# A change to a kernel

A Trainium2 kernel in Tile for eight cores. Each change is traced through the code before it is run; then its result is given, and at the end why.

## The inputs

From the reference program:

~~~python
kernel_name = 'mk_metaformer_d1_conv_nhwc768_r4_23c597'
~~~

The reference program's inputs, by name, type and shape, before any split over the cores:

~~~text
x: bfloat16 [2, 48, 48, 192]
L0_conv_registers: bfloat16 [16, 192]
L0_conv_qkv_w: bfloat16 [576, 192]
L0_conv_qkv_b: bfloat16 [576]
L0_conv_out_w: bfloat16 [192, 192]
L0_conv_out_b: bfloat16 [192]
L0_ffn_gate_w: bfloat16 [16, 192]
L0_ffn_w1: bfloat16 [16, 512, 192]
L0_ffn_w2: bfloat16 [16, 192, 512]
L0_ffn_w3: bfloat16 [16, 512, 192]
L0_ffn_sw1: bfloat16 [1024, 192]
L0_ffn_sw2: bfloat16 [192, 1024]
L0_ffn_sw3: bfloat16 [1024, 192]
~~~

## The kernel

This version passes the check below.

~~~python
import numpy as np
import ml_dtypes
import concourse.bass as bass
import concourse.tile as tile
from concourse import mybir
from concourse.kernels.custom_comms.mesh import tile_mesh_allgather_device
BF = mybir.dt.bfloat16
F16 = mybir.dt.float16
F32 = mybir.dt.float32
I32 = mybir.dt.int32
U32 = mybir.dt.uint32
U16 = mybir.dt.uint16
ACT = mybir.ActivationFunctionType
ALU = mybir.AluOpType
AX = mybir.AxisListType
PSUM = bass.MemoryType.PSUM
DRAM = bass.MemoryType.DRAM
CS = [0, 7, 14, 21, 28, 35, 41]
QR = [(0, 10), (4, 17), (11, 24), (18, 31), (25, 38), (32, 44), (38, 48)]
QOFF = [0, 120, 276, 432, 588, 744, 888]
NEG = -1.0e30
GC = [0, 10, 20, 30, 38, 48]
TS = [120, 120, 120, 96, 120]
TB = [0, 120, 240, 360, 456, 576]
CAP = 128
def input_shard_spec():
    return {}
def _consts():
    b = np.zeros((32, 1008), np.float32)
    for t in range(7):
        q0, q1 = QR[t]
        nq = q1 - q0
        blk = np.zeros((32, 12, nq), np.float32)
        for r in range(12):
            blk[r, r, :] = 1.0
        for i in range(7):
            kc = CS[t] + i
            for q in range(q0, q1):
                s = min(max(q - 3, 0), 41)
                ok = s <= kc <= s + 6 and not (t == 5 and kc == 41)
                blk[12 + i, :, q - q0] = 0.0 if ok else NEG
        b[:, QOFF[t]:QOFF[t] + 12 * nq] = blk.reshape(32, -1)
    mb = np.tile(b, (4, 1))
    mk = np.zeros((8, 32, 18, 7), np.float32)
    for p in range(8):
        for r in range(12):
            fq = 12 * p + r
            img, pos = divmod(fq, 48)
            s = min(max(pos - 3, 0), 41)
            for f in range(18):
                fk = 12 * p - 3 + f
                ok = 0 <= fk < 96 and fk // 48 == img and s <= fk % 48 <= s + 6
                mk[p, r, f, :] = 0.0 if ok else NEG
        for i in range(7):
            mk[p, 12 + i, :, i] = 1.0
        mk[p, 19] = 1.0
    mk = np.tile(mk.reshape(8, 32, 126), (1, 4, 1)).reshape(8 * 128, 126)
    ident = np.eye(128, dtype=np.float32)
    ir = np.zeros((128, 2, 192), np.float32)
    ir[:, 0, 0:128] = np.eye(128)
    for p in range(64, 128):
        ir[p, 1, 64 + p] = 1.0
    tri = np.triu(np.ones((128, 128), np.float32), 1)
    ones = np.ones((128, 128), np.float32)
    row = np.arange(128)
    cm = np.zeros((128, 4, 32), np.float32)
    cmk = np.zeros((128, 4, 16), np.float32)
    for j in range(4):
        cm[(row // 16) % 4 == j, j, :] = 1.0
        cmk[row // 32 == j, j, :] = 1.0
    cst = np.concatenate([ident, ir.reshape(128, 384), tri, ones, cm.reshape(128, 128), cmk.reshape(128, 64)], 1)
    bf = lambda a: np.ascontiguousarray(a).astype(ml_dtypes.bfloat16)
    return bf(mb), bf(mk), bf(cst)
def kernel(tc, ins, outs):
    nc = tc.nc
    v, s, g, pe, sp = nc.vector, nc.scalar, nc.gpsimd, nc.tensor, nc.sync
    x = ins["x"].rearrange("b h w d -> (b h w) d")
    qkv_w, qkv_b = ins["L0_conv_qkv_w"], ins["L0_conv_qkv_b"]
    regs, out_w, out_b = ins["L0_conv_registers"], ins["L0_conv_out_w"], ins["L0_conv_out_b"]
    gate_w = ins["L0_ffn_gate_w"]
    w1 = ins["L0_ffn_w1"].rearrange("e i d -> (e i) d")
    w3 = ins["L0_ffn_w3"].rearrange("e i d -> (e i) d")
    w2 = ins["L0_ffn_w2"].rearrange("e d i -> (e d) i")
    sw1, sw3, sw2 = ins["L0_ffn_sw1"], ins["L0_ffn_sw3"], ins["L0_ffn_sw2"]
    out = outs[0].rearrange("b h w d -> (b h w) d")
    mb_np, mk_np, cst_np = _consts()
    mb_d, mk_d, cst_d = (nc.inline_tensor(mb_np, name="c_mb"), nc.inline_tensor(mk_np, name="c_mk"),
                         nc.inline_tensor(cst_np, name="c_cst"))
    from contextlib import ExitStack
    with ExitStack() as es:
        W = es.enter_context(tc.sbuf_pool(name="wts", bufs=1))
        D = es.enter_context(tc.tile_pool(name="dr", bufs=1, space=DRAM))
        R = es.enter_context(tc.sbuf_pool(name="rot", bufs=2))
        P = es.enter_context(tc.tile_pool(name="ps", bufs=1, space=PSUM))
        ea = es.enter_context(ExitStack())
        A = ea.enter_context(tc.sbuf_pool(name="att", bufs=1, reuse_waits="tile"))
        pid = nc.partition_id()
        top = (12 * pid - 3 * ((pid + 7) >> 3)) * 48
        bot = (12 * pid + 12 - 3 * ((pid + 1) >> 3)) * 48
        top = top.with_bounds(min_val=0, max_val=4608 - 144)
        bot = bot.with_bounds(min_val=0, max_val=4608 - 144)
        own = pid * 576
        NB = {"s": 4, "m": 1, "o": 3}
        def ps(name, tag, dt=F32, n=512):
            return P.tile([128, n], dt, name=name, tag=tag, bufs=NB[tag])
        PEO = mybir.EngineType.PE
        es.enter_context(tc.manual_schedule(engines={mybir.EngineType.SP}))
        man = es.enter_context(ExitStack())
        man.enter_context(tc.manual_schedule(engines={PEO}))
        s.preload_act_table_set("natural_log_exp_and_others")
        xh = A.tile([108, 8, 192], BF, name="xh")
        s.dma_start(out=xh[18:90], in_=x[bass.ds(own, 576), :].rearrange("(p t) d -> p t d", t=8))
        def tr(dst, src):
            o = dst if len(dst.shape) == 3 else dst.rearrange("p (a f) -> p a f", a=1)
            sp.dma_start_transpose(out=o, in_=src)
        wq = A.tile([128, 2, 576], BF, name="wq")
        sp.dma_start(out=xh[0:18], in_=x[bass.ds(top, 144), :].rearrange("(p t) d -> p t d", t=8))
        sp.dma_start(out=xh[90:108], in_=x[bass.ds(bot, 144), :].rearrange("(p t) d -> p t d", t=8))
        tr(wq[:, 0, :], qkv_w[:, 0:128])
        tr(wq[:, 1, :], qkv_w[:, 64:192])
        cst = W.tile([128, 960], BF, name="cst")
        ident = cst[:, 0:128]
        ires = cst[:, 128:512].rearrange("p (a d) -> p a d", a=2)
        tri = cst[:, 512:640]
        ones = cst[:, 640:768]
        cm = cst[:, 768:896].rearrange("p (j e) -> p j e", j=4)
        cmk = cst[:, 896:960].rearrange("p (j e) -> p j e", j=4)
        g.dma_start(out=wq[96:97, 0, :], in_=qkv_b.rearrange("(a n) -> a n", a=1))
        g.dma_start(out=cst[:], in_=cst_d[:, :])
        mk = A.tile([128, 126], BF, name="mk")
        g.dma_start(out=mk[:], in_=mk_d[bass.ds(pid * 128, 128), :])
        mb = A.tile([128, 1008], BF, name="mb")
        g.dma_start(out=mb[:], in_=mb_d[:, :])
        rg = A.tile([128, 2, 16], BF, name="rg")
        tr(rg[:, 0, :], regs[:, 0:128])
        tr(rg[:, 1, :], regs[:, 64:192])
        gw = W.tile([128, 2, 16], BF, name="gw")
        xr = A.tile([128, 2, 576], BF, name="xr")
        wo = A.tile([96, 2, 192], BF, name="wo")
        s.dma_start(out=wo[:], in_=out_w.rearrange("(a p) d -> p a d", a=2))
        tr(xr[:, 0, :], x[bass.ds(own, 576), 0:128])
        tr(xr[:, 1, :], x[bass.ds(own, 576), 64:192])
        tr(gw[:, 0, :], gate_w[:, 0:128])
        tr(gw[:, 1, :], gate_w[:, 64:192])
        sw1t = W.tile([128, 2, 1024], BF, name="sw1t")
        sw3t = W.tile([128, 2, 1024], BF, name="sw3t")
        sw2t = W.tile([128, 8, 192], BF, name="sw2t")
        for a, c0 in ((0, 0), (1, 64)):
            tr(sw1t[:, a, :], sw1[:, c0:c0 + 128])
            tr(sw3t[:, a, :], sw3[:, c0:c0 + 128])
        tr(sw2t[:], sw2[:, :])
        w1t, w3t, w2t = [], [], []
        def ld_w(c):
            t1 = W.tile([128, 2, 2048], BF, name=f"w1t{c}")
            t3 = W.tile([128, 2, 2048], BF, name=f"w3t{c}")
            t2 = W.tile([128, 4, 768], BF, name=f"w2t{c}")
            for a, c0 in ((0, 0), (1, 64)):
                tr(t1[:, a, :], w1[c * 2048:(c + 1) * 2048, c0:c0 + 128])
                tr(t3[:, a, :], w3[c * 2048:(c + 1) * 2048, c0:c0 + 128])
            tr(t2[:], w2[c * 768:(c + 1) * 768, :])
            w1t.append(t1)
            w3t.append(t3)
            w2t.append(t2)
        ld_w(0)
        ld_w(1)
        ld_w(2)
        eps1 = W.tile([128, 2], F32, name="eps1")
        v.memset(eps1[:, 0:1], 1e-6)
        v.memset(eps1[:, 1:2], 1e-5)
        mhalf = W.tile([128, 1], F32, name="mhalf")
        v.memset(mhalf[:], -0.5)
        xn = A.tile([108, 8, 320], BF, name="xn")
        xnv = xn[:].rearrange("p t (a w) -> p t a w", a=2)
        v.memset(xn[:, :, 96:160], 0.0)
        v.memset(xn[:, :, 96:97], 1.0)
        wqk = A.tile([128, 2, 24, 32], BF, name="wqk")
        g.memset(wqk[:], 0.0)
        vv = A.tile([126, 7, 12, 32], BF, name="vv")
        g.memset(vv[:, :, :, 16:32], 1.0)
        kreg = A.tile([128, 4, 128], BF, name="kreg")
        g.memset(kreg[:], 0.0)
        vreg = A.tile([128, 3, 128], BF, name="vreg")
        g.memset(vreg[:], 0.0)
        rgp = A.tile([128, 2, 8, 16], BF, name="rgp")
        g.memset(rgp[:], 0.0)
        mt = [A.tile([128, 384], BF, name=f"mt{i}") for i in range(2)]
        for m_ in mt:
            g.memset(m_[:], 1.0)
        wop = A.tile([96, 2, 12, 32], BF, name="wop")
        g.memset(wop[:], 0.0)
        xn2 = W.tile([128, 5, 320], BF, name="xn2")
        xn2v = xn2[:].rearrange("p t (a w) -> p t a w", a=2)
        g.memset(xn2[:, :, 96:160], 0.0)
        io16 = W.tile([128, 16], F32, name="io16")
        g.iota(io16[:], pattern=[[1, 16]], base=0, channel_multiplier=0, allow_small_or_imprecise_dtypes=True)
        slid = W.tile([128, 16], F32, name="slid")
        g.iota(slid[:], pattern=[[128, 16]], base=0, channel_multiplier=1, allow_small_or_imprecise_dtypes=True)
        iob = W.tile([1, 16], BF, name="iob")
        g.iota(iob[:], pattern=[[128, 16]], base=0, channel_multiplier=0, allow_small_or_imprecise_dtypes=True)
        lim = W.tile([128, 16], F32, name="lim")
        g.iota(lim[:], pattern=[[128, 16]], base=128, channel_multiplier=0, allow_small_or_imprecise_dtypes=True)
        iot = W.tile([128, 576], F16, name="iot")
        g.iota(iot[:], pattern=[[1, 576]], base=0, channel_multiplier=0, allow_small_or_imprecise_dtypes=True)
        meta = xn2[:, :, 256:264].bitcast(F32)
        for i in range(5):
            g.iota(meta[:, i, 0:1], pattern=[[0, 1]], base=TB[i], channel_multiplier=1, allow_small_or_imprecise_dtypes=True)
        zt = A.tile([128, 2112], BF, name="zt")
        g.memset(zt[:], 0.0)
        xs = D.tile([2048, 264], U16, name="xs")
        st = A.tile([108, 8, 6], F32, name="st")
        mv = A.tile([108, 8, 2], F32, name="mv")
        rs = A.tile([108, 8], F32, name="rs")
        for t in range(8):
            v.bn_stats(out=st[:, t, :], in_=xh[:, t, :])
        for t in range(8):
            v.bn_aggr(out=mv[:, t, :], in_=st[:, t, :])
        s.activation(out=rs[:], in_=mv[:, :, 1], func=ACT.Ln, bias=eps1[0:108, 0:1])
        s.activation(out=rs[:], in_=rs[:], func=ACT.Exp, scale=-0.5)
        nb = A.tile([108, 8], F32, name="nb")
        v.scalar_tensor_tensor(out=nb[:], in0=mv[:, :, 0], scalar=-1.0, in1=rs[:], op0=ALU.mult, op1=ALU.mult)
        for t in range(8):
            o, i = xnv[:, t, :, 0:96], xh[:, t, :].rearrange("p (a d) -> p a d", a=2)
            if t in (5, 6, 7):
                s.activation(out=o, in_=i, func=ACT.Identity, scale=rs[:, t:t + 1], bias=nb[:, t:t + 1])
            else:
                v.tensor_scalar(out=o, in0=i, scalar1=mv[:, t, 0:1], scalar2=rs[:, t:t + 1], op0=ALU.subtract, op1=ALU.mult)
        wz = A.tile([128, 512], BF, name="wz")
        v.memset(wz[:], 0.0)
        def warm(n):
            pw = ps("pw", "m")
            for _ in range(n):
                pe.matmul(pw[:], lhsT=wz[:, 0:128], rhs=wz[:], start=True, stop=True, skip_group_check=True)
        warm(27)
        v.tensor_copy(wqk[32:64, 1, :, 0:16], wq[32:64, 1, 0:384].rearrange("p (h e) -> p h e", e=16))
        v.tensor_copy(wqk[64:128, 1, :, 0:16], wq[64:128, 1, 0:384].rearrange("p (h e) -> p h e", e=16))
        v.tensor_copy(wqk[0:97, 0, :, 0:16], wq[0:97, 0, 0:384].rearrange("p (h e) -> p h e", e=16))
        xf = A.tile([128, 2, 864], BF, name="xf")
        xk = A.tile([128, 2, 7, 126], BF, name="xk")
        pts = [ps(f"xt{a}", "s", BF, 1024) for a in range(2)]
        for t in range(8):
            for a in range(2):
                pe.transpose(pts[a][:, t * 108:(t + 1) * 108], xn[:, t, a * 128:(a + 1) * 128] if a == 0 else xn[:, t, 128:256],
                             ident[0:108, 0:108])
        warm(10)
        for a in range(2):
            o = xf[:, a, :].rearrange("p (q t) -> p q t", t=8)
            i = pts[a][:, 0:864].rearrange("p (t q) -> p q t", t=8)
            (v.tensor_copy if a == 0 else s.copy)(o, i)
        for a in range(2):
            f = xf[:, a, :].rearrange("p (f c) -> p f c", c=48)
            eng = (v, s)[a]
            cp = v.tensor_copy
            v.tensor_copy(xk[:, a, 0:6, :].rearrange("p t (f c) -> p t f c", c=7), f[:, :, 0:42].rearrange("p f (t c) -> p t f c", c=7))
            cp(xk[:, a, 6, :].rearrange("p (f c) -> p f c", c=7), f[:, :, 41:48])
        qT = A.tile([128, 3, 576], BF, name="qT")
        kT = A.tile([128, 3, 7, 126], BF, name="kT")
        ne = 0
        def ev(o, i):
            nonlocal ne
            ne += 1
            (v.tensor_copy if ne % 2 or ne > 10 else s.copy)(o, i)
        def wl(a, h0):
            return wqk[:, a, h0:h0 + 4, :].rearrange("p h e -> p (h e)")
        def do_q(gg, h):
            pq = ps("pq", "o")
            for a in range(2):
                pe.matmul(pq[:, 0:288], lhsT=wl(a, gg * 4), rhs=xf[:, a, 144 + h * 288:144 + h * 288 + 288],
                          start=(a == 0), stop=(a == 1))
            ev(qT[:, gg, h * 288:(h + 1) * 288], pq[:, 0:288])
        def do_k(gg, t0, t1):
            pk = ps("pk", "o")
            n = (t1 - t0) * 126
            for a in range(2):
                pe.matmul(pk[:, 0:n], lhsT=wl(a, 12 + gg * 4), rhs=xk[:, a, t0:t1, :].rearrange("p t n -> p (t n)"),
                          start=(a == 0), stop=(a == 1))
            ev(kT[:, gg, t0:t1, :].rearrange("p t n -> p (t n)"), pk[:, 0:n])
        def do_v(t):
            pv = ps("pv", "o")
            for a in range(2):
                pe.matmul(pv[0:126, 0:192], lhsT=xk[:, a, t, :], rhs=wq[:, a, 384:576], start=(a == 0), stop=(a == 1))
            v.tensor_copy(vv[:, t, :, 0:16], pv[0:126, 0:192].rearrange("p (h e) -> p h e", e=16))
        preg = A.tile([128, 2, 576], BF, name="preg")
        g.memset(preg[64:128, 1, :], 0.0)
        def do_kreg():
            v.memset(rg[96:97, 0, :], 1.0)
            pr = ps("pr", "m")
            for gg in range(3):
                for a in range(2):
                    pe.matmul(pr[:, gg * 16:gg * 16 + 16], lhsT=wl(a, 12 + gg * 4), rhs=rg[:, a, :],
                              start=(a == 0), stop=(a == 1))
            kv = kreg[:].rearrange("p a b -> p (a b)")
            for gg in range(3):
                v.tensor_tensor(out=kv[:, gg * 192:gg * 192 + 64].rearrange("p (j r) -> p j r", j=4),
                                in0=pr[:, gg * 16:gg * 16 + 16].unsqueeze(1).broadcast_to([128, 4, 16]), in1=cmk, op=ALU.mult)
        def do_vreg():
            for lo, hi, a in ((0, 97, 0), (32, 64, 1), (64, 128, 1)):
                g.tensor_copy(rgp[lo:hi, a, :, :], rg[lo:hi, a, :].unsqueeze(1).broadcast_to([hi - lo, 8, 16]))
            pr2 = ps("pr2", "m")
            for a in range(2):
                pe.matmul(pr2[:, 0:192], lhsT=rgp[:, a, :, :].rearrange("p j r -> p (j r)"), rhs=wq[:, a, 384:576],
                          start=(a == 0), stop=(a == 1))
            for gg in range(3):
                q = slice(64, 128) if gg == 1 else slice(0, 64)
                o = vreg[q, gg, :].rearrange("p (j e) -> p j e", j=4)
                v.tensor_tensor(out=o[:, :, 0:16], in0=pr2[q, gg * 64:gg * 64 + 64].rearrange("p (j e) -> p j e", j=4),
                                in1=cm[q, :, 0:16], op=ALU.mult)
                g.tensor_copy(o[:, :, 16:32], cm[q, :, 16:32])
        def do_sreg(pr_, h):
            p2 = ps("p2", "o")
            m = 128 if pr_ == 0 else 64
            ks = (0, 1) if pr_ == 0 else (3,)
            for sl_ in ks:
                gg = 2 if sl_ == 3 else sl_
                pe.matmul(p2[0:m, 0:288], lhsT=kreg[:, sl_, 0:m], rhs=qT[:, gg, h * 288:(h + 1) * 288],
                          start=(sl_ == ks[0]), stop=(sl_ == ks[-1]))
            s.activation(out=preg[0:m, pr_, h * 288:(h + 1) * 288], in_=p2[0:m, 0:288], func=ACT.Exp, scale=0.25)
        woT = W.tile([128, 3, 192], BF, name="woT")
        def do_wo():
            g.tensor_copy(wop[:, :, :, 0:16], wo[:].rearrange("p a (h e) -> p a h e", e=16))
            po = ps("po", "m", BF, 1024)
            for gg in range(3):
                for a in range(2):
                    pe.transpose(po[:, gg * 192 + a * 96:gg * 192 + a * 96 + 96],
                                 wop[:, a, gg * 4:gg * 4 + 4, :].rearrange("p h e -> p (h e)"), ident[0:96, 0:96])
            v.tensor_copy(woT[:].rearrange("p g d -> p (g d)"), po[:, 0:576])
            g.dma_start(out=woT[16:17, 0, :], in_=out_b.rearrange("(a n) -> a n", a=1))
        oT = [W.tile([128, 384], BF, name=f"oT{a}") for a in range(5)]
        rr = W.tile([128, 5, 12], F32, name="rr")
        obank, closed = {}, {}
        def after(b, a):
            tc.add_manual_dep(b.ins, a.ins.name,
                              mybir.DependencyInfo(mybir.DependencyClass.NoSync, mybir.DependencyReason.DATA),
                              reason="order")
        qv = qT[:].rearrange("p g (r c) -> p g r c", c=48)
        prv = preg[:].rearrange("p g (r c) -> p g r c", c=48)
        shuf = [16 + i % 16 for i in range(32)]
        def open_q(a):
            ob = ps("ob", "o")
            obank[a] = ob
            w, n = GC[a + 1] - GC[a], TS[a]
            for gg in range(3):
                pe.matmul(ob[:, gg * n:(gg + 1) * n].rearrange("p (r c) -> p r c", c=w), lhsT=vreg[:, gg, :],
                          rhs=prv[:, gg // 2, :, GC[a]:GC[a + 1]], start=(gg == 0), stop=False, skip_group_check=True)
            if 3 * n % 32:
                pe.matmul(ob[:, 3 * n:3 * n + 24], lhsT=vreg[:, 0, :], rhs=preg[:, 0, 0:24], start=False, stop=False,
                          skip_group_check=True)
        def close_q(a):
            ob = obank[a]
            nb = (3 * TS[a] + 31) // 32
            n = nb * 32
            b3 = lambda t_: t_.rearrange("p (b r) -> p b r", r=32)
            d = R.tile([128, 384], F32, name="d", tag="d")
            v.transpose(out=d[:, 0:n], in_=ob[:, 0:n])
            v.reciprocal(rr[:, a, 0:nb], b3(d[:, 0:n])[:, :, 16])
            m_ = mt[a % 2]
            v.tensor_tensor(out=b3(m_[:, 0:n])[:, :, 0:16], in0=b3(d[:, 0:n])[:, :, 0:16],
                            in1=rr[:, a, 0:nb].unsqueeze(2).broadcast_to([128, nb, 16]), op=ALU.mult)
            closed[a] = v.transpose(out=oT[a][:, 0:n], in_=m_[:, 0:n])
        pbuf, lastexp = {}, {}
        def scores(t, pair):
            q0, q1 = QR[t]
            nq = q1 - q0
            n = 12 * nq
            js = (0, 1) if pair == 0 else (2, 3)
            sb = {j: ps("sc", "s") for j in js}
            for j in js:
                sl = slice(32 * j, 32 * j + 32)
                pe.matmul(sb[j][0:126, 0:3 * n].rearrange("p (g n) -> p g n", g=3), lhsT=mk[sl, :],
                          rhs=mb[sl, QOFF[t]:QOFF[t] + n].unsqueeze(1).broadcast_to([32, 3, n]), start=True, stop=False,
                          skip_group_check=True, tile_position=(32 * j, 0))
            for gg in range(3):
                for j in js:
                    sl = slice(32 * j, 32 * j + 32)
                    pe.matmul(sb[j][0:126, gg * n:(gg + 1) * n].rearrange("p (r c) -> p r c", c=nq),
                              lhsT=kT[sl, gg, t, :], rhs=qv[sl, gg, :, q0:q1], start=False, stop=(gg == 2),
                              skip_group_check=True, tile_position=(32 * j, 0))
            for j in js:
                p = R.tile([126, 468], BF, name="p", tag="p", bufs=10)
                lastexp[0] = s.activation(out=p[:, 0:3 * n], in_=sb[j][0:126, 0:3 * n], func=ACT.Exp, scale=0.25)
                pbuf[t, j] = p
        last = {0: 1, 1: 3, 2: 4, 3: 5, 4: 6}
        def av(t):
            q0, q1 = QR[t]
            nq = q1 - q0
            n = 12 * nq
            ov = [(a, max(q0, GC[a]), min(q1, GC[a + 1])) for a in range(5)]
            ov = [(a, c0, c1) for a, c0, c1 in ov if c0 < c1]
            for a, c0, c1 in ov:
                if a not in obank:
                    open_q(a)
            for a, c0, c1 in ov:
                w, m = GC[a + 1] - GC[a], TS[a]
                for gg in range(3):
                    for j in range(4):
                        pe.matmul(obank[a][32 * j:32 * j + 32, gg * m:(gg + 1) * m]
                                  .rearrange("p (r c) -> p r c", c=w)[:, :, c0 - GC[a]:c1 - GC[a]],
                                  lhsT=vv[:, t, gg * 4 + j, :],
                                  rhs=pbuf[t, j][:, gg * n:(gg + 1) * n].rearrange("p (r c) -> p r c", c=nq)[:, :, c0 - q0:c1 - q0],
                                  start=False, stop=False, skip_group_check=True, tile_position=(0, 32 * j))
            for a in range(5):
                if last[a] == t:
                    close_q(a)
        xrq = W.tile([128, 2, 576], BF, name="xrq")
        def do_xrq():
            for a in range(2):
                for q in range(5):
                    g.tensor_copy(xrq[:, a, TB[q]:TB[q + 1]].rearrange("p (r c) -> p r c", r=12),
                                  xr[:, a, :].rearrange("p (r c) -> p r c", c=48)[:, :, GC[q]:GC[q + 1]])
        xrf = xrq
        ts = [W.tile([128, 192], F32, name=f"ts{i}") for i in range(5)]
        xT2 = W.tile([128, 2, 576], BF, name="xT2")
        sel = [W.tile([128, 16], BF, name=f"sel{i}") for i in range(5)]
        scs = []
        pows, later = {}, []
        slots = xn2[:, :, 262:266].bitcast(F32)
        def post(i, late):
            k = TS[i]
            bank = ps("post", "m" if i < 2 else "o")
            rt = lambda nm, shp, dt=F32: W.tile(shp, dt, name=f"{nm}{i}")
            pp = bank
            for gg in range(3):
                pe.matmul(pp[0:k, 0:192], lhsT=oT[i][:, gg * k:(gg + 1) * k], rhs=woT[:, gg, :], start=(gg == 0), stop=False)
            for a in range(2):
                pe.matmul(pp[0:k, 0:192], lhsT=xrf[:, a, TB[i]:TB[i + 1]], rhs=ires[:, a, :], start=False, stop=(a == 1))
            st2, mv2, rs2 = rt("st2", [128, 6]), rt("mv2", [128, 2]), rt("rs2", [128, 1])
            v.bn_stats(out=st2[0:k], in_=pp[0:k, 0:192])
            v.bn_aggr(out=mv2[0:k], in_=st2[0:k])
            v.tensor_scalar(out=rs2[0:k], in0=mv2[0:k, 1:2], scalar1=1e-5, scalar2=None, op0=ALU.add)
            pows[i] = g.tensor_tensor(out=rs2[0:k], in0=rs2[0:k], in1=mhalf[0:k], op=ALU.pow)
            (s.copy if late else v.tensor_copy)(ts[i][0:k], pp[0:k, 0:192])
            v.tensor_scalar(out=xn2v[0:k, i, :, 0:96], in0=ts[i][0:k].rearrange("p (a d) -> p a d", a=2),
                            scalar1=mv2[0:k, 0:1], scalar2=rs2[0:k], op0=ALU.subtract, op1=ALU.mult)
            yield
            px = bank[:].bitcast(BF)[:, 384:640]
            for a in range(2):
                pe.transpose(px[:, a * 128:a * 128 + k], xn2[0:k, i, a * 128:a * 128 + 128], ident[0:k, 0:k])
            (s.copy if late else v.tensor_copy)(xT2[:, :, TB[i]:TB[i + 1]], px.rearrange("p (a n) -> p a n", a=2)[:, :, 0:k])
            yield
            pg = bank[:, 320:336]
            for a in range(2):
                pe.matmul(pg[0:k, 0:16], lhsT=xT2[:, a, TB[i]:TB[i + 1]], rhs=gw[:, a, :], start=(a == 0), stop=(a == 1))
            m8, i8 = rt("m8", [128, 8]), rt("i8", [128, 8], U32)
            s12 = rt("s12", [128, 2, 16], BF)
            nm, ex = rt("nm", [128, 1]), rt("ex", [128, 17])
            lg = pg[0:k, 0:16]
            v.max(out=m8[0:k], in_=lg)
            v.max_index(out=i8[0:k], in_max=m8[0:k], in_values=lg)
            v.tensor_tensor(out=s12[0:k], in0=io16[0:k].unsqueeze(1).broadcast_to([k, 2, 16]),
                            in1=i8[0:k, 0:2].unsqueeze(2).broadcast_to([k, 2, 16]), op=ALU.is_equal)
            v.tensor_tensor(out=sel[i][0:k], in0=s12[0:k, 0, :], in1=s12[0:k, 1, :], op=ALU.add)
            v.tensor_scalar(out=nm[0:k], in0=m8[0:k, 0:1], scalar1=(-0.5 if late else -1.0), scalar2=None, op0=ALU.mult)
            sm, r2 = meta[0:k, i, 1:2], meta[0:k, i, 2:3]
            if late:
                after(s.activation(out=ex[0:k, 0:16], in_=lg, func=ACT.Tanh, scale=0.5, bias=nm[0:k]), lastexp[0])
                after(s.activation(out=ex[0:k, 16:17], in_=m8[0:k, 1:2], func=ACT.Tanh, scale=0.5, bias=nm[0:k]), lastexp[0])
            else:
                s.activation(out=ex[0:k, 0:16], in_=lg, func=ACT.Exp, bias=nm[0:k], accum_out=sm)
                lastexp[1] = s.activation(out=ex[0:k, 16:17], in_=m8[0:k, 1:2], func=ACT.Exp, bias=nm[0:k])
            yield
            prk = bank[:, 336:352]
            pe.matmul(prk[0:k, 0:16], lhsT=ones[0:1, 0:k], rhs=iob[:], start=True, stop=False)
            for i2 in range(i):
                pe.matmul(prk[0:k, 0:16], lhsT=ones[0:TS[i2], 0:k], rhs=sel[i2][0:TS[i2]], start=False, stop=False)
            pe.matmul(prk[0:k, 0:16], lhsT=tri[0:k, 0:k], rhs=sel[i][0:k], start=False, stop=True)
            ov, rk, sli, jk = rt("ov", [128, 16]), rt("rk", [128, 16]), rt("sli", [128, 2], I32), rt("jk", [128, 16])
            v.tensor_tensor(out=ov[0:k], in0=prk[0:k, 0:16], in1=lim[0:k], op=ALU.is_ge)
            v.scalar_tensor_tensor(out=rk[0:k], in0=ov[0:k], scalar=65536.0, in1=prk[0:k, 0:16], op0=ALU.mult, op1=ALU.add)
            for h in range(2):
                v.scalar_tensor_tensor(out=jk[0:k], in0=s12[0:k, h, :], scalar=1.0, in1=rk[0:k], op0=ALU.mult, op1=ALU.mult,
                                       accum_out=slots[0:k, i, h:h + 1])
            v.tensor_copy(sli[0:k], slots[0:k, i, :])
            if late:
                v.tensor_scalar(out=ex[0:k], in0=ex[0:k], scalar1=-1.0, scalar2=1.0, op0=ALU.mult, op1=ALU.add)
                v.reciprocal(ex[0:k, 0:16], ex[0:k, 0:16])
                v.reciprocal(r2, ex[0:k, 16:17])
                v.tensor_reduce(out=sm, in_=ex[0:k, 0:16], axis=AX.X, op=ALU.add)
            else:
                v.tensor_scalar(out=sm, in0=sm, scalar1=0.5, scalar2=8.0, op0=ALU.mult, op1=ALU.add)
                v.tensor_scalar(out=r2, in0=ex[0:k, 16:17], scalar1=0.5, scalar2=0.5, op0=ALU.mult, op1=ALU.add)
            for h in range(2):
                sc = g.indirect_dma_start(out=xs[:], out_offset=bass.IndirectOffsetOnAxis(ap=sli[0:k, h:h + 1], axis=0),
                                          in_=xn2[0:k, i, 0:264].bitcast(U16), in_offset=None, bounds_check=2047, oob_is_err=False)
                later.append((i, sc))
                for o in scs:
                    tc.declare_no_dep(sc.ins, o.ins, reason="distinct rows")
                scs.append(sc)
            yield
        active = []
        def slot():
            for p in list(active):
                try:
                    next(p)
                except StopIteration:
                    active.remove(p)
        for gg in range(3):
            for h in range(2):
                do_q(gg, h)
        for gg in range(3):
            do_k(gg, 0, 4)
        scores(0, 0)
        do_kreg()
        scores(0, 1)
        do_v(0)
        do_v(1)
        for gg in range(3):
            do_k(gg, 4, 7)
        scores(1, 0)
        do_vreg()
        for h in range(2):
            do_sreg(0, h)
        do_v(2)
        for h in range(2):
            do_sreg(1, h)
        scores(1, 1)
        do_wo()
        do_xrq()
        g.dma_start(out=xs[0:1024, :].rearrange("(p t) c -> p (t c)", t=8), in_=zt[:].bitcast(U16))
        g.dma_start(out=xs[1024:2048, :].rearrange("(p t) c -> p (t c)", t=8), in_=zt[:].bitcast(U16))
        po_ = [post(i, i > 0) for i in range(5)]
        nx = lambda i: next(po_[i], None)
        slotA = {5: (0,), 6: (1,)}
        slotB = {3: (0,), 4: (0,), 5: (0, 1), 6: (2, 1)}
        for t in range(1, 7):
            if t > 1:
                scores(t, 0)
                if t == 2:
                    av(0)
                for i in slotA.get(t, ()):
                    nx(i)
                if t < 6:
                    do_v(t + 1)
                scores(t, 1)
                av(t - 1)
            for i in slotB.get(t, ()):
                nx(i)
        av(6)
        ea.close()
        B = es.enter_context(tc.sbuf_pool(name="moe", bufs=1, reuse_waits="tile"))
        hs = B.tile([128, 8, 576], BF, name="hs")
        acc = None
        def silu_mult(bank, n, o):
            sg = R.tile([128, 240], BF, name="sg", tag="sg", bufs=3)
            after(s.activation(out=sg[:, 0:n], in_=bank[:, 0:n], func=ACT.Silu), lastexp[0])
            i0, i1 = bank[:, n:2 * n], sg[:, 0:n]
            if len(o.shape) == 3:
                i0, i1 = (t_.rearrange("p (b c) -> p b c", b=2) for t_ in (i0, i1))
            v.tensor_tensor(out=o, in0=i0, in1=i1, op=ALU.mult)
        def shared(ibs, c):
            n = c.stop - c.start
            bank = ps("sh", "s")
            first = True
            for wi, w_ in enumerate((sw1t, sw3t)):
                for bi, ib in enumerate(ibs):
                    o0 = (wi * len(ibs) + bi) * n
                    for a in range(2):
                        pe.matmul(bank[:, o0:o0 + n], lhsT=w_[:, a, ib * 128:ib * 128 + 128], rhs=xT2[:, a, c],
                                  start=first, stop=(a == 1), skip_group_check=True)
                        first = False
            if len(ibs) == 1:
                silu_mult(bank, n, hs[:, ibs[0], c])
            else:
                silu_mult(bank, 2 * n, hs[:, ibs[0]:ibs[0] + 2, c])
        acc = [None] * 3
        def aslot(i, k):
            return acc[i // 2][0:k, (i % 2) * 192:(i % 2) * 192 + 192]
        def zdown(i):
            k = TS[i]
            if i % 2 == 0:
                acc[i // 2] = ps("acc", "o")
            for ib in range(8):
                pe.matmul(aslot(i, k), lhsT=hs[:, ib, TB[i]:TB[i + 1]], rhs=sw2t[:, ib, :],
                          start=(ib == 0 and i % 2 == 0), stop=False, skip_group_check=True)
        c0, c1_ = slice(0, 240), slice(240, 456)
        seq = [0, 1, "1", "2", 2, 3, "3", "1", "2", 4, 5, "4", "3", "2", 6, "3", "4", 7, "4", "3", "4", "1"]
        for u in seq:
            if isinstance(u, str):
                nx(int(u))
            else:
                shared((u,), c0)
        for p_ in po_:
            for _ in p_:
                pass
        zdown(0)
        zdown(1)
        for ib in range(8):
            shared((ib,), c1_)
        zdown(2)
        zdown(3)
        for ib in range(0, 8, 2):
            shared((ib, ib + 1), slice(456, 576))
        zdown(4)
        for i, sc in later:
            after(sc, pows[{0: 1, 1: 3}.get(i, 4)])
        tb = B.tile([128, 16, 4], F32, name="tb")
        rd = []
        xe = []
        for c in range(4):
            xc = B.tile([128, 2, 512], BF, name=f"xe{c}")
            xe.append(xc)
            for a in range(2):
                rd.append(sp.dma_start_transpose(out=xc[:, a, :].bitcast(U16).rearrange("p (a f) -> p a f", a=1),
                                                 in_=xs[c * 512:c * 512 + 512, a * 128:a * 128 + 128]))
            if c == 0:
                rd.append(s.dma_start(out=tb[:].bitcast(U16), in_=xs[:, 256:264].rearrange("(e p) c -> p e c", p=128)))
        ld_w(3)
        for r_ in rd:
            for sc in scs:
                tc.add_manual_dep(r_.ins, sc.ins.name,
                                  mybir.DependencyInfo(mybir.DependencyClass.Sync, mybir.DependencyReason.DATA),
                                  reason="scatter rows")
        wsl = W.tile([128, 16], F32, name="wsl")
        t1_ = W.tile([128, 16], F32, name="t1_")
        t2_ = W.tile([128, 16], F32, name="t2_")
        v.tensor_scalar(out=t1_[:], in0=tb[:, :, 1], scalar1=2.0, scalar2=-16.0, op0=ALU.mult, op1=ALU.add)
        v.reciprocal(t1_[:], t1_[:])
        v.tensor_scalar(out=t2_[:], in0=tb[:, :, 2], scalar1=2.0, scalar2=-2.0, op0=ALU.mult, op1=ALU.add)
        v.tensor_tensor(out=wsl[:], in0=tb[:, :, 3], in1=slid[:], op=ALU.not_equal)
        v.tensor_tensor(out=wsl[:], in0=wsl[:], in1=t2_[:], op=ALU.mult)
        v.scalar_tensor_tensor(out=wsl[:], in0=wsl[:], scalar=1.0, in1=t1_[:], op0=ALU.add, op1=ALU.mult)
        ys, hts = [], []
        def comb(ex):
            C = R.tile([128, 576], BF, name="C", tag="C", bufs=3)
            v.tensor_scalar(out=C[:], in0=iot[:], scalar1=tb[:, ex, 0:1], scalar2=wsl[:, ex:ex + 1],
                            op0=ALU.is_equal, op1=ALU.mult)
            for i in range(5):
                k = TS[i]
                pe.matmul(aslot(i, k), lhsT=C[:, TB[i]:TB[i + 1]], rhs=ys[ex][:], start=False, stop=(ex == 15),
                          skip_group_check=True)
        def down(ex):
            c, el = divmod(ex, 4)
            py = ps("py", "m")
            for ib in range(4):
                pe.matmul(py[:, 0:192], lhsT=hts[ex][:, ib * 128:ib * 128 + 128], rhs=w2t[c][:, ib, el * 192:el * 192 + 192],
                          start=(ib == 0), stop=(ib == 3))
            y = R.tile([128, 192], BF, name="y", tag="y", bufs=3)
            s.copy(y[:], py[:, 0:192])
            ys.append(y)
        for ex in range(16):
            c, el = divmod(ex, 4)
            p1 = ps("pe1", "s")
            p3 = ps("pe3", "s")
            for (pt_, wt) in ((p1, w1t[c]), (p3, w3t[c])):
                for ib in range(4):
                    o0 = el * 512 + ib * 128
                    for a in range(2):
                        pe.matmul(pt_[:, ib * 128:ib * 128 + 128], lhsT=wt[:, a, o0:o0 + 128],
                                  rhs=xe[c][:, a, el * 128:el * 128 + 128], start=(a == 0), stop=(a == 1))
            sg = R.tile([128, 512], BF, name="sge", tag="sge")
            s.activation(out=sg[:], in_=p1[:], func=ACT.Silu)
            ht = R.tile([128, 512], BF, name="ht", tag="ht")
            v.tensor_tensor(out=ht[:], in0=p3[:], in1=sg[:], op=ALU.mult)
            hts.append(ht)
            if ex >= 1:
                down(ex - 1)
            if ex >= 2:
                comb(ex - 2)
        down(15)
        comb(14)
        comb(15)
        every = B.tile([96, 48, 192], BF, name="every")
        grp = [list(range(8))]
        res = []
        for i in range(5):
            k = TS[i]
            r_ = W.tile([k, 192], BF, name=f"res{i}")
            v.tensor_tensor(out=r_[:], in0=aslot(i, k), in1=ts[i][0:k], op=ALU.add)
            res.append(r_)
        ov_ = out.rearrange("(n w) d -> n w d", w=48)
        with tc.collective(replica_groups=grp, shared_outs=[every[:]], sems=6) as cc:
            for i in range(5):
                cs = slice(GC[i], GC[i + 1])
                inc = cc.remote_dma_broadcast_einops(
                    every[:, cs, :], res[i][:].rearrange_multi_partition("(r w) d -> r w d", r=12),
                    remote_sem=cc.sems[i], local_sem=cc.sems[5], repeat="R r w d -> S (R r) w d")
                cc.wait_inc(cc.sems[i], inc, acquire=[every[:, cs, :]])
            cc.wait_inc(cc.sems[5], 5 * nc.gpsimd.remote_dma_broadcast_local_sem_inc,
                        acquire_for_writing=[r_[:] for r_ in res], block_collective=True)
        for i in range(5):
            (sp, s)[i % 2].dma_start(out=ov_[:, GC[i]:GC[i + 1], :], in_=every[:, GC[i]:GC[i + 1], :])
~~~

## The check

Each version is built for the chip and then run in the instruction-level simulator with its race detector on. The run must end, and the outputs must be finite and agree with the reference within bounds. A version can fail by a data race, a semaphore race, a deadlock, NaN or inf, wrong values, a read of memory that it has not written, or a refusal by the build. The simulator fills memory that was never written with NaN and refuses most reads of bytes that still belong to an earlier tile. Tile gives a tile its slot at its first write; tiles of one tag take their slots in the order in which the code first writes them, while other ready work may be reordered; a deadlock over slots is found when the kernel is built.

## Change 1, to the kernel above

~~~diff
--- before.py
+++ after.py
@@ -107,7 +107,7 @@
         es.enter_context(tc.manual_schedule(engines={mybir.EngineType.SP}))
         man = es.enter_context(ExitStack())
         man.enter_context(tc.manual_schedule(engines={PEO}))
-        s.preload_act_table_set("natural_log_exp_and_others")
+        s.preload_act_table_set("exp_and_others")
         xh = A.tile([108, 8, 192], BF, name="xh")
         s.dma_start(out=xh[18:90], in_=x[bass.ds(own, 576), :].rearrange("(p t) d -> p t d", t=8))
         def tr(dst, src):
@@ -164,9 +164,6 @@
         ld_w(0)
         ld_w(1)
         ld_w(2)
-        eps1 = W.tile([128, 2], F32, name="eps1")
-        v.memset(eps1[:, 0:1], 1e-6)
-        v.memset(eps1[:, 1:2], 1e-5)
         mhalf = W.tile([128, 1], F32, name="mhalf")
         v.memset(mhalf[:], -0.5)
         xn = A.tile([108, 8, 320], BF, name="xn")
@@ -176,18 +173,19 @@
         wqk = A.tile([128, 2, 24, 32], BF, name="wqk")
         g.memset(wqk[:], 0.0)
         vv = A.tile([126, 7, 12, 32], BF, name="vv")
-        g.memset(vv[:, :, :, 16:32], 1.0)
         kreg = A.tile([128, 4, 128], BF, name="kreg")
         g.memset(kreg[:], 0.0)
         vreg = A.tile([128, 3, 128], BF, name="vreg")
         g.memset(vreg[:], 0.0)
         rgp = A.tile([128, 2, 8, 16], BF, name="rgp")
         g.memset(rgp[:], 0.0)
+        wop = A.tile([96, 2, 12, 32], BF, name="wop")
+        g.memset(wop[:], 0.0)
+        g.tensor_copy(wop[:, :, :, 0:16], wo[:].rearrange("p a (h e) -> p a h e", e=16))
+        early = g.memset(vv[:, :, :, 16:32], 1.0)
         mt = [A.tile([128, 384], BF, name=f"mt{i}") for i in range(2)]
         for m_ in mt:
             g.memset(m_[:], 1.0)
-        wop = A.tile([96, 2, 12, 32], BF, name="wop")
-        g.memset(wop[:], 0.0)
         xn2 = W.tile([128, 5, 320], BF, name="xn2")
         xn2v = xn2[:].rearrange("p t (a w) -> p t a w", a=2)
         g.memset(xn2[:, :, 96:160], 0.0)
@@ -204,8 +202,6 @@
         meta = xn2[:, :, 256:264].bitcast(F32)
         for i in range(5):
             g.iota(meta[:, i, 0:1], pattern=[[0, 1]], base=TB[i], channel_multiplier=1, allow_small_or_imprecise_dtypes=True)
-        zt = A.tile([128, 2112], BF, name="zt")
-        g.memset(zt[:], 0.0)
         xs = D.tile([2048, 264], U16, name="xs")
         st = A.tile([108, 8, 6], F32, name="st")
         mv = A.tile([108, 8, 2], F32, name="mv")
@@ -214,8 +210,8 @@
             v.bn_stats(out=st[:, t, :], in_=xh[:, t, :])
         for t in range(8):
             v.bn_aggr(out=mv[:, t, :], in_=st[:, t, :])
-        s.activation(out=rs[:], in_=mv[:, :, 1], func=ACT.Ln, bias=eps1[0:108, 0:1])
-        s.activation(out=rs[:], in_=rs[:], func=ACT.Exp, scale=-0.5)
+        v.tensor_scalar(out=rs[:], in0=mv[:, :, 1], scalar1=1e-6, scalar2=None, op0=ALU.add)
+        g.tensor_tensor(out=rs[:], in0=rs[:], in1=mhalf[0:108].broadcast_to([108, 8]), op=ALU.pow)
         nb = A.tile([108, 8], F32, name="nb")
         v.scalar_tensor_tensor(out=nb[:], in0=mv[:, :, 0], scalar=-1.0, in1=rs[:], op0=ALU.mult, op1=ALU.mult)
         for t in range(8):
@@ -224,34 +220,11 @@
                 s.activation(out=o, in_=i, func=ACT.Identity, scale=rs[:, t:t + 1], bias=nb[:, t:t + 1])
             else:
                 v.tensor_scalar(out=o, in0=i, scalar1=mv[:, t, 0:1], scalar2=rs[:, t:t + 1], op0=ALU.subtract, op1=ALU.mult)
-        wz = A.tile([128, 512], BF, name="wz")
-        v.memset(wz[:], 0.0)
-        def warm(n):
-            pw = ps("pw", "m")
-            for _ in range(n):
-                pe.matmul(pw[:], lhsT=wz[:, 0:128], rhs=wz[:], start=True, stop=True, skip_group_check=True)
-        warm(27)
         v.tensor_copy(wqk[32:64, 1, :, 0:16], wq[32:64, 1, 0:384].rearrange("p (h e) -> p h e", e=16))
         v.tensor_copy(wqk[64:128, 1, :, 0:16], wq[64:128, 1, 0:384].rearrange("p (h e) -> p h e", e=16))
         v.tensor_copy(wqk[0:97, 0, :, 0:16], wq[0:97, 0, 0:384].rearrange("p (h e) -> p h e", e=16))
         xf = A.tile([128, 2, 864], BF, name="xf")
         xk = A.tile([128, 2, 7, 126], BF, name="xk")
-        pts = [ps(f"xt{a}", "s", BF, 1024) for a in range(2)]
-        for t in range(8):
-            for a in range(2):
-                pe.transpose(pts[a][:, t * 108:(t + 1) * 108], xn[:, t, a * 128:(a + 1) * 128] if a == 0 else xn[:, t, 128:256],
-                             ident[0:108, 0:108])
-        warm(10)
-        for a in range(2):
-            o = xf[:, a, :].rearrange("p (q t) -> p q t", t=8)
-            i = pts[a][:, 0:864].rearrange("p (t q) -> p q t", t=8)
-            (v.tensor_copy if a == 0 else s.copy)(o, i)
-        for a in range(2):
-            f = xf[:, a, :].rearrange("p (f c) -> p f c", c=48)
-            eng = (v, s)[a]
-            cp = v.tensor_copy
-            v.tensor_copy(xk[:, a, 0:6, :].rearrange("p t (f c) -> p t f c", c=7), f[:, :, 0:42].rearrange("p f (t c) -> p t f c", c=7))
-            cp(xk[:, a, 6, :].rearrange("p (f c) -> p f c", c=7), f[:, :, 41:48])
         qT = A.tile([128, 3, 576], BF, name="qT")
         kT = A.tile([128, 3, 7, 126], BF, name="kT")
         ne = 0
@@ -264,9 +237,11 @@
         def do_q(gg, h):
             pq = ps("pq", "o")
             for a in range(2):
-                pe.matmul(pq[:, 0:288], lhsT=wl(a, gg * 4), rhs=xf[:, a, 144 + h * 288:144 + h * 288 + 288],
+                pe.matmul(pq[:, 0:288].rearrange("p (r c) -> p r c", c=24), lhsT=wl(a, gg * 4),
+                          rhs=xf[:, a, 144:720].rearrange("p (r c) -> p r c", c=48)[:, :, h * 24:h * 24 + 24],
                           start=(a == 0), stop=(a == 1))
-            ev(qT[:, gg, h * 288:(h + 1) * 288], pq[:, 0:288])
+            ev(qT[:, gg, :].rearrange("p (r c) -> p r c", c=48)[:, :, h * 24:h * 24 + 24],
+               pq[:, 0:288].rearrange("p (r c) -> p r c", c=24))
         def do_k(gg, t0, t1):
             pk = ps("pk", "o")
             n = (t1 - t0) * 126
@@ -316,7 +291,6 @@
             s.activation(out=preg[0:m, pr_, h * 288:(h + 1) * 288], in_=p2[0:m, 0:288], func=ACT.Exp, scale=0.25)
         woT = W.tile([128, 3, 192], BF, name="woT")
         def do_wo():
-            g.tensor_copy(wop[:, :, :, 0:16], wo[:].rearrange("p a (h e) -> p a h e", e=16))
             po = ps("po", "m", BF, 1024)
             for gg in range(3):
                 for a in range(2):
@@ -324,6 +298,12 @@
                                  wop[:, a, gg * 4:gg * 4 + 4, :].rearrange("p h e -> p (h e)"), ident[0:96, 0:96])
             v.tensor_copy(woT[:].rearrange("p g d -> p (g d)"), po[:, 0:576])
             g.dma_start(out=woT[16:17, 0, :], in_=out_b.rearrange("(a n) -> a n", a=1))
+        wz = A.tile([128, 512], BF, name="wz")
+        v.memset(wz[:], 0.0)
+        def warm(n):
+            pw = ps("pw", "m")
+            for _ in range(n):
+                pe.matmul(pw[:], lhsT=wz[:, 0:128], rhs=wz[:], start=True, stop=True, skip_group_check=True)
         oT = [W.tile([128, 384], BF, name=f"oT{a}") for a in range(5)]
         rr = W.tile([128, 5, 12], F32, name="rr")
         obank, closed = {}, {}
@@ -492,34 +472,57 @@
                     next(p)
                 except StopIteration:
                     active.remove(p)
+        warm(24)
+        do_kreg()
+        do_vreg()
+        do_wo()
+        warm(4)
+        pts = [ps(f"xt{a}", "s", BF, 1024) for a in range(2)]
+        for t in range(8):
+            for a in range(2):
+                pe.transpose(pts[a][:, t * 108:(t + 1) * 108], xn[:, t, a * 128:(a + 1) * 128] if a == 0 else xn[:, t, 128:256],
+                             ident[0:108, 0:108])
+        warm(4)
+        for a in range(2):
+            o = xf[:, a, :].rearrange("p (q t) -> p q t", t=8)
+            i = pts[a][:, 0:864].rearrange("p (t q) -> p q t", t=8)
+            (v.tensor_copy if a == 0 else s.copy)(o, i)
+        for a in range(2):
+            f = xf[:, a, :].rearrange("p (f c) -> p f c", c=48)
+            eng = (v, s)[a]
+            cp = v.tensor_copy
+            v.tensor_copy(xk[:, a, 0:6, :].rearrange("p t (f c) -> p t f c", c=7), f[:, :, 0:42].rearrange("p f (t c) -> p t f c", c=7))
+            cp(xk[:, a, 6, :].rearrange("p (f c) -> p f c", c=7), f[:, :, 41:48])
         for gg in range(3):
-            for h in range(2):
-                do_q(gg, h)
+            do_q(gg, 0)
         for gg in range(3):
-            do_k(gg, 0, 4)
+            do_k(gg, 0, 2)
         scores(0, 0)
-        do_kreg()
+        do_v(0)
         scores(0, 1)
-        do_v(0)
-        do_v(1)
+        for gg in range(3):
+            do_q(gg, 1)
+        for gg in range(3):
+            do_k(gg, 2, 4)
+        scores(1, 0)
         for gg in range(3):
             do_k(gg, 4, 7)
-        scores(1, 0)
-        do_vreg()
         for h in range(2):
             do_sreg(0, h)
-        do_v(2)
+        do_v(1)
+        scores(1, 1)
         for h in range(2):
             do_sreg(1, h)
-        scores(1, 1)
-        do_wo()
+        do_v(2)
+        zt = A.tile([128, 2112], BF, name="zt")
+        g.memset(zt[:], 0.0)
         do_xrq()
         g.dma_start(out=xs[0:1024, :].rearrange("(p t) c -> p (t c)", t=8), in_=zt[:].bitcast(U16))
         g.dma_start(out=xs[1024:2048, :].rearrange("(p t) c -> p (t c)", t=8), in_=zt[:].bitcast(U16))
         po_ = [post(i, i > 0) for i in range(5)]
         nx = lambda i: next(po_[i], None)
-        slotA = {5: (0,), 6: (1,)}
-        slotB = {3: (0,), 4: (0,), 5: (0, 1), 6: (2, 1)}
+        slotA = {6: (1,)}
+        slotB = {3: (0,), 4: (0,), 5: (0,), 6: (0,)}
         for t in range(1, 7):
             if t > 1:
                 scores(t, 0)
@@ -533,19 +536,25 @@
                 av(t - 1)
             for i in slotB.get(t, ()):
                 nx(i)
-        av(6)
-        ea.close()
-        B = es.enter_context(tc.sbuf_pool(name="moe", bufs=1, reuse_waits="tile"))
-        hs = B.tile([128, 8, 576], BF, name="hs")
+        hs = W.tile([128, 8, 576], BF, name="hs")
         acc = None
-        def silu_mult(bank, n, o):
+        def silu_mult(bank, n, o, th):
             sg = R.tile([128, 240], BF, name="sg", tag="sg", bufs=3)
-            after(s.activation(out=sg[:, 0:n], in_=bank[:, 0:n], func=ACT.Silu), lastexp[0])
-            i0, i1 = bank[:, n:2 * n], sg[:, 0:n]
+            a_ = s.activation(out=sg[:, 0:n], in_=bank[:, 0:n], func=ACT.Tanh if th else ACT.Silu, scale=0.5 if th else 1.0)
+            after(a_, lastexp[0])
+            if th:
+                lastexp[2] = a_
+                v.scalar_tensor_tensor(out=sg[:, 0:n], in0=sg[:, 0:n], scalar=1.0, in1=bank[:, 0:n], op0=ALU.add, op1=ALU.mult)
+            else:
+                after(a_, lastexp[2])
+            i0, i1 = sg[:, 0:n], bank[:, n:2 * n]
             if len(o.shape) == 3:
                 i0, i1 = (t_.rearrange("p (b c) -> p b c", b=2) for t_ in (i0, i1))
-            v.tensor_tensor(out=o, in0=i0, in1=i1, op=ALU.mult)
-        def shared(ibs, c):
+            if th:
+                v.scalar_tensor_tensor(out=o, in0=i0, scalar=0.5, in1=i1, op0=ALU.mult, op1=ALU.mult)
+            else:
+                v.tensor_tensor(out=o, in0=i0, in1=i1, op=ALU.mult)
+        def shared(ibs, c, th=False):
             n = c.stop - c.start
             bank = ps("sh", "s")
             first = True
@@ -557,9 +566,9 @@
                                   start=first, stop=(a == 1), skip_group_check=True)
                         first = False
             if len(ibs) == 1:
-                silu_mult(bank, n, hs[:, ibs[0], c])
+                silu_mult(bank, n, hs[:, ibs[0], c], th)
             else:
-                silu_mult(bank, 2 * n, hs[:, ibs[0]:ibs[0] + 2, c])
+                silu_mult(bank, 2 * n, hs[:, ibs[0]:ibs[0] + 2, c], th)
         acc = [None] * 3
         def aslot(i, k):
             return acc[i // 2][0:k, (i % 2) * 192:(i % 2) * 192 + 192]
@@ -570,25 +579,53 @@
             for ib in range(8):
                 pe.matmul(aslot(i, k), lhsT=hs[:, ib, TB[i]:TB[i + 1]], rhs=sw2t[:, ib, :],
                           start=(ib == 0 and i % 2 == 0), stop=False, skip_group_check=True)
-        c0, c1_ = slice(0, 240), slice(240, 456)
-        seq = [0, 1, "1", "2", 2, 3, "3", "1", "2", 4, 5, "4", "3", "2", 6, "3", "4", 7, "4", "3", "4", "1"]
-        for u in seq:
-            if isinstance(u, str):
-                nx(int(u))
-            else:
-                shared((u,), c0)
+        tl = [slice(TB[i], TB[i + 1]) for i in range(5)]
+        c1_ = slice(240, 456)
+        F = {0: [((b, b + 1), tl[0], True) for b in range(0, 8, 2)], 1: [((b, b + 1), tl[1], True) for b in range(0, 8, 2)],
+             2: [((b,), c1_) for b in range(8)], 4: [((b, b + 1), tl[4]) for b in range(0, 8, 2)]}
+        def f(i):
+            if F[i]:
+                shared(*F[i].pop(0))
+        f(0)
+        nx(1)
+        f(0)
+        av(6)
+        ea.close()
+        B = es.enter_context(tc.sbuf_pool(name="moe", bufs=1, reuse_waits="tile"))
+        nx(2)
+        f(0)
+        nx(1)
+        f(0)
+        for i in (1, 2):
+            f(1)
+            nx(3 if i == 1 else 1)
+            nx(2)
+        f(1)
+        nx(4)
+        nx(3)
+        f(1)
+        nx(2)
+        nx(3)
+        f(2)
+        nx(4)
+        f(2)
+        nx(3)
+        nx(4)
+        f(2)
+        f(2)
+        nx(4)
+        f(2)
+        zdown(0)
+        zdown(1)
         for p_ in po_:
             for _ in p_:
                 pass
-        zdown(0)
-        zdown(1)
-        for ib in range(8):
-            shared((ib,), c1_)
-        zdown(2)
-        zdown(3)
-        for ib in range(0, 8, 2):
-            shared((ib, ib + 1), slice(456, 576))
-        zdown(4)
+        for _ in range(3):
+            f(2)
+        for _ in range(4):
+            f(4)
+        for i in (2, 3, 4):
+            zdown(i)
         for i, sc in later:
             after(sc, pows[{0: 1, 1: 3}.get(i, 4)])
         tb = B.tile([128, 16, 4], F32, name="tb")
~~~

### Trace

1. Diff in order.
 - The preloaded activation set changes name.
 - `eps1` goes. `wop` fill and copy move up, the `vv` ones memset moves down (the name `early` is unused), and `zt` moves down.
 - `rs` is now a Vector add plus a GpSimd `pow` with `mhalf[0:108].broadcast_to([108, 8])`.
 - `warm`, the `pts` transposes and the `xf`/`xk` copies move after the `post` definitions, with warm counts 24, 4, 4.
 - `do_q` writes 24-column halves instead of 288-element halves.
 - The prologue order changes: `do_kreg`, `do_vreg`, `do_wo` (tag "m") come first, and `do_k` is split (0,2), (2,4), (4,7).
 - `slotA = {6: (1,)}` and `slotB = {3: (0,), 4: (0,), 5: (0,), 6: (0,)}` replace the old tables. They step the `post` generators.
 - `hs` moves from pool B to W (9216 B). `silu_mult` and `shared` gain a Tanh form. The tail order of `f`, `nx`, `av(6)` and `zdown` is new.

2. Space, since `hs` now lives beside A, summed as if every W tile coexisted with A, padded to 32 B.
 - W: cst 1920, gw 64, sw 4096+4096+3072, four weight sets 4*(8192+8192+6144)=90112, mhalf 32, xn2 3200, io16/slid/iob/lim 224, iot 1152, woT 1152, oT 3840, rr 256, xrq 2304, ts 3840, xT2 2304, sel 160, post tiles 5*576=2880, wsl/t1_/t2_ 192, res 1920, hs 9216. Sum 136032.
 - R: d 3072, p 9600, sg 1440, C 3456, y 1152, sge 2048, ht 2048. Sum 22816.
 - A: xh 3072, wq 2304, mk 256, mb 2016, rg 64, xr 2304, wo 768, xn 5120, wqk 3072, vv 5376, kreg 1024, vreg 768, rgp 512, mt 1536, wop 1536, zt 4224, st/mv/rs/nb 320, wz 1024, xf 3456, xk 3552, qT 3456, kT 5312, preg 2304. Sum 53376.
 - Total 212224 against about 208 KiB, about 212,800 B. The Trainium skill's SBUF page gives about 208 KiB usable after the descriptor scratch. It fits by about 600 B, even counted this way.

3. The new `rs` path: Vector writes `rs`, then GpSimd reads `rs` and `mhalf`, both in SBUF, and writes `rs` in fp32. `mhalf` is set by `v.memset(mhalf[:], -0.5)` before it. The tracked dependencies order the engines. Variance plus 1e-6 to the power -0.5 matches the former Ln/Exp result.

4. Does the `do_q` split leave columns unwritten before use? `do_q(gg, 0)` writes columns 0..23 of every 48. `scores(0, .)` reads 0..9, within that. `scores(1, 0)` reads 4..16 and follows `do_q(gg, 1)` anyway. `do_sreg` reads all 48 columns, after both halves. K tile 0 is ready from `do_k(gg, 0, 2)`. Every read has its writer ahead of it.

5. Prologue on tag "m", which has one slot (`NB = {"s": 4, "m": 1, "o": 3}`): `pw`, `pr`, `pr2`, `po`, `pw`, `pw`. Each tile's matmuls and its reader are written before the next tile's first matmul. `do_kreg` sets `rg[96:97, 0, :]` before `do_vreg` reads it. No overlap of lifetimes here.

6. Now the `post` generators. `bank = ps("post", "m" if i < 2 else "o")` is untouched by the diff, so posts 0 and 1 both use the single "m" slot. A generator has four stages: pp and normalisation; `px` transposes; `pg`; `prk = bank[:, 336:352]`. All four use the same `bank`. Running the loop:
 - t=3, slotB: post 0 stage 1; it first-writes the "m" slot.
 - t=4, slotB: post 0 stage 2.
 - t=5: slotA has no entry 5 now; slotB gives post 0 stage 3.
 - t=6: `scores(6, 0)`, then slotA gives `nx(1)`: post 1 stage 1. Its first matmul writes a new "m" tile. Next come `scores(6, 1)` and `av(5)`, then slotB gives `nx(0)`: post 0 stage 4.

7. Can post 1 get a slot at t=6? Post 0's tile still has accessors to come: the `prk` matmuls of stage 4 and the Vector reads `v.tensor_tensor(out=ov[0:k], in0=prk[0:k, 0:16], ...)` and the following `scalar_tensor_tensor`. A tile is released only after all its accessors. So post 1's `pe.matmul(pp[0:k, 0:192], ...)` waits for post 0's `prk` work.

8. Could the tensor queue run post 0's `prk` matmul first? `man.enter_context(tc.manual_schedule(engines={PEO}))` puts the tensor engine under the written order, and no printed line closes `man` before this point. The `prk` matmul is written after post 1's first matmul, with `scores(6, 1)` and `av(5)` between. The earlier instruction on that queue needs the slot that only the later one helps free: a cycle.

9. Count check against the old tables: t=3 stage 1, t=4 stage 2, t=5 slotA stage 3, t=5 slotB `(0, 1)` stage 4 of post 0 and only then stage 1 of post 1. The old order finished post 0 before starting post 1. Removing `5: (0,)` from slotA pushed stage 4 one step later, while post 1 kept its t=6 slotA call, so the cycle is new.

10. The rest, briefly.
 - `f(0)` is called 4 times, `f(1)` 4, `f(2)` 5+3=8, `f(4)` 4, matching the lists. Paired tiles use 4*120=480 of 512 columns.
 - `lastexp[2]` is set by the first Tanh call, before any Silu use.
 - Tanh algebra: (tanh(x/2)+1)*x*0.5 equals silu. Each `scalar_tensor_tensor` has one PSUM input.
 - Tag "o": posts 2, 3 and 4 each complete four `nx` calls before `zdown(0)` takes `acc`, so no second cycle shows there.

11. Weighing: space, initialisation and arithmetic all hold. The one-slot "m" tag is asked for a second tile while the first is still needed by a later instruction of the same in-order queue. This holds on every schedule and is met while the kernel is built. The forecast is a slot deadlock between post 1 stage 1 and post 0 stage 4.

Verdict before the run: it deadlocks (chance of passing: 5 in 100).

### Result

The version deadlocked.

~~~text
concourse.bass_interp.DeadlockException: Deadlock detected!
Tile post_853 (needed by I-854, InstMatmult from kernel.py::402) is waiting for a slot of tag 'm' of pool 'ps' (bufs=1); all of that tag's slots are held by post_669.
If the tiles on a line above must be live at the same time, raise bufs= for their tag or give some of them another tag.
Core 0, ins I-855, InstMatmult from kernel.py::402 deadlocked waiting for instruction I-854, InstMatmult from kernel.py::402 to start in instruction I-855
Core 0, ins I-856, InstMatmult from kernel.py::402 deadlocked waiting for instruction I-855, InstMatmult from kernel.py::402 to start in instruction I-856
Core 0, ins I-857, InstMatmult from kernel.py::404 deadlocked waiting for instruction I-856, InstMatmult from kernel.py::402 to start in instruction I-857
Core 0, ins I-858, InstMatmult from kernel.py::404 deadlocked waiting for instruction I-857, InstMatmult from kernel.py::404 to start in instruction I-858
Core 0, ins I-862, InstBNStats from kernel.py::406 deadlocked waiting for instruction I-858, InstMatmult from kernel.py::404 to complete in instruction I-862
Core 0, ins I-863, InstBNStatsAggregate from kernel.py::407 deadlocked waiting for instruction I-862, InstBNStats from kernel.py::406 to complete in instruction I-863
Core 0, ins I-864, InstTensorScalarPtr from kernel.py::408 deadlocked waiting for instruction I-863, InstBNStatsAggregate from kernel.py::407 to complete in instruction I-864
Core 0, ins I-865, InstTensorTensor from kernel.py::409 deadlocked waiting for instruction I-864, InstTensorScalarPtr from kernel.py::408 to complete in instruction I-865
Core 0, ins I-866, InstTensorCopy from kernel.py::410 deadlocked waiting for instruction I-862, InstBNStats from kernel.py::406 to complete in instruction I-866
Core 0, ins I-867, InstTensorScalarPtr from kernel.py::411 deadlocked waiting for instruction I-86
~~~

## Trying a fix

Steps 6 to 8 found it: `post_853` is the bank of post 1 and `post_669` that of post 0. I-854 is post 1's first `pp` matmul, written ahead of post 0's `prk` stage, which must come first in the one slot of tag 'm'.

~~~diff
--- before.py
+++ after.py
@@ -522,6 +522,6 @@
         po_ = [post(i, i > 0) for i in range(5)]
         nx = lambda i: next(po_[i], None)
-        slotA = {6: (1,)}
-        slotB = {3: (0,), 4: (0,), 5: (0,), 6: (0,)}
+        slotA = {}
+        slotB = {3: (0,), 4: (0,), 5: (0,), 6: (0, 1)}
         for t in range(1, 7):
             if t > 1:
~~~

Post 0 now writes stages 1 to 4 at t=3, 4, 5 and 6, and post 1 opens its bank only after the fourth. Post 1 still gets stages 2 to 4 from the three later `nx(1)` calls. `later` ties post 0's scatters to `pows[1]`, written after them as in the passing kernel, and that pow needs no scatter. Tag 'o' and the orders of `sel` and `xT2` also hold. A remaining risk is a hidden race. Chance of passing: 85 in 100.

The patched version passed the check.

The pass confirms that writing all four stages of post 0 before post 1's first matmul cures the deadlock for the check; the patched version was not run on a chip. Post 1's stage 1 gives up its place between `scores(6, 0)` and `scores(6, 1)`; the rest of the change stays. By the written order, putting `5: (0,)` back in `slotA` would also serve, but that was not run.

## Why change 1 failed

The rule that decides the case is Tile's: a tile's slot is released only after all its accessors, and here those include the Vector reads of `prk`. `manual_schedule(engines={PEO})` keeps the tensor matmuls in written order. Before the change, the entries for t = 5, `(0,)` in `slotA` and `(0, 1)` in `slotB`, wrote post 0's stages 3 and 4 ahead of post 1's stage 1.

On a chip. The build stops while the instructions are being ordered, so no program exists and nothing reaches a chip.

The trace in hindsight. Steps 6 to 8 decided it, and they hold. Step 9's comparison with the old tables recounts correctly, as do the 212224 bytes and the `f` and `nx` counts. Two slips, harmless to the finding. Step 1 says "`warm`" moves "after the `post` definitions": its definition lands after `do_wo`, before `post`; only its calls follow. Step 5 says "Each tile's matmuls and its reader": three of the six tiles, the `pw` ones, have no reader. The stop settled the slot cycle; the patched version's pass supports the space, initialisation and arithmetic steps, since it keeps those lines.

To carry over. When stages of generators that share a one-slot PSUM tag are rescheduled, list the calls in written order, and check that the holder's last stage comes before the next generator's first matmul on a manually ordered engine.
